# A change to a kernel

A Trainium2 kernel in raw Bass for eight cores. Each change is traced through the code before it is run; then its result is given, and at the end why.

## The inputs

From the reference program:

~~~python
kernel_name = 'mk_adj_preln_d2_adj_r2_28f679'
~~~

The reference program's inputs, by name, type and shape, before any split over the cores:

~~~text
x: float32 [3327, 512]
adj: float32 [3327, 3327]
L0_gnn_weight: float32 [512, 512]
L0_gnn_bias: float32 [512]
L1_gnn_rel_pair_index: int32 [10000, 2]
L1_gnn_Wq: float32 [512, 512]
L1_gnn_bq: float32 [512]
L1_gnn_Wk: float32 [512, 512]
L1_gnn_bk: float32 [512]
~~~

## The kernel

This version passes the check below. Parts that the changes do not touch are left out, as marked.

~~~python
from contextlib import ExitStack
import concourse.bass as bass
import concourse.mybir as mybir
import numpy as np
ALU = mybir.AluOpType
ACT = mybir.ActivationFunctionType
AX = mybir.AxisListType
F32 = mybir.dt.float32
F16 = mybir.dt.float16
BF16 = mybir.dt.bfloat16
I32 = mybir.dt.int32
U32 = mybir.dt.uint32
CORES = 8
P = 128
BANK = 512
N, D = 3327, 512
C = D // P
T = -(-N // P)
NP = T * P
R = -(-N // CORES)
BLOCKS = [(b, min(P, R - b)) for b in range(0, R, P)]
FIRST_ROWS = [min(c * R, N - R) for c in range(CORES)]
HEADS = 8
DK = D // HEADS
PAIRS = 10000
EPS = 1e-5
PARTS = 4
PART_ROWS = P // PARTS
PART_COLS = D // PARTS
assert BLOCKS[-1][1] == PART_ROWS
MASKED = 1e30
SELF_SCORE = 1e-7
GROUP = P
GROUPS = NP // GROUP
H_SCALE = 8.0
ADJ_SCALE = 256.0
G_SCALE = 0.5
W_SCALE = 64.0
def spans(sizes):
    firsts = [sum(sizes[:k]) for k in range(len(sizes))]
    return list(zip(firsts, sizes)), [k for k, n in enumerate(sizes) for _ in range(n)]
LOADS, LOAD_OF = spans([1] * 8 + [2] * 9)
STEPS, STEP_OF = spans([1] * 8 + [2] * 9)
LEAD = 3
COUNTS = {9: (0, 2), 10: (2, 2), 11: (4, 2), 13: (6, 2), 14: (8, 2)}
LATE_COUNTS = [(10, 9), (19, 7)]
CHUNKS = [*COUNTS.values(), *LATE_COUNTS]
RING = 8
H_RING = 4
WARM_UP = 16
W_LOAD = 11
W_STEP = 11
W_OPS = 2
assert (len(STEPS) - W_STEP) * W_OPS == 3 * C
assert all(sum(n for _, n in parts) == T for parts in (LOADS, STEPS, CHUNKS))
def gnn_kernel(nc, dram):
    with ExitStack() as ctx:
        own = {
            "x1": ctx.enter_context(nc.sbuf_tensor("x1_own", [P, len(BLOCKS), D], F32)),
            "h2": ctx.enter_context(nc.sbuf_tensor("h2_own", [P, len(BLOCKS), D], F32)),
            "x1_last": ctx.enter_context(nc.sbuf_tensor("x1_last", [P, PART_COLS], F32)),
            "h2_last": ctx.enter_context(nc.sbuf_tensor("h2_last", [P, PART_COLS], F32)),
            "rstd": ctx.enter_context(nc.sbuf_tensor("rstd_own", [P, len(BLOCKS)], F32)),
            "flag": ctx.enter_context(nc.sbuf_tensor("flag", [1, 1], I32)),
        }
        psum = ctx.enter_context(nc.psum_tensor("psum", [P, 8, BANK], F32))
        own["h2_acc"] = [psum[:, bank, :] for bank in (2, 3, C)]
        stored = [ctx.enter_context(nc.semaphore(f"stored{b}")) for b in range(len(BLOCKS))]
        flag_made = ctx.enter_context(nc.semaphore("flag_made"))
        unpacked = ctx.enter_context(nc.semaphore("unpacked"))
        h2_kept = ctx.enter_context(nc.semaphore("h2_kept"))
        engines = (nc.sync, nc.gpsimd, nc.scalar, nc.vector, nc.tensor)
        finish_rows = own_rows(nc, dram, own, psum, stored, flag_made, ctx)
        for engine in engines:
            engine.br("rows_end")
        with nc.body("general_path"):
            for engine in engines:
                for b in range(len(BLOCKS)):
                    engine.wait_ge(stored[b], 16)
            last = len(BLOCKS) - 1
            for b in range(last):
                nc.vector.tensor_scalar(own["h2"][:, b, :], own["h2_acc"][b], own["rstd"][:, b:b + 1], None, ALU.mult)
            ins = nc.vector.tensor_scalar(own["h2_last"][:], own["h2_last"][:], own["rstd"][:, last:], None, ALU.mult)
            ins.then_inc(h2_kept, 1)
            for engine in engines:
                engine.wait_ge(h2_kept, 1)
            for name in ("x1", "h2"):
                for q in range(PARTS):
                    nc.sync.dma_start(own[name][0:PART_ROWS, len(BLOCKS) - 1, q * PART_COLS:(q + 1) * PART_COLS],
                                      own[name + "_last"][q * PART_ROWS:(q + 1) * PART_ROWS, :]).then_inc(unpacked, 16)
            for engine in engines:
                engine.wait_ge(unpacked, 16 * 2 * PARTS)
            with ExitStack() as full:
                h2_all = full.enter_context(nc.sbuf_tensor("h2_all", [P, T, D], F32))
                kT = full.enter_context(nc.sbuf_tensor("kT", [P, C, NP], F32))
                all_keys(nc, dram, psum, h2_all, kT)
                attention(nc, dram, own, psum, h2_all, kT, stored)
            nc.br("rows_done")
        nc.switch_bb("rows_end")
        finish_rows()
        for engine in engines:
            engine.wait_ge(flag_made, 1)
        ones_found = nc.values_load(own["flag"][0:1, 0:1], min_val=0, max_val=2 * P * T * R,
                                     skip_runtime_bounds_check_because="it is a sum over elements of adj")
        for engine in engines:
            engine.br_cond(ones_found > 0, "general_path", "rows_done")
        nc.switch_bb("rows_done")
        for b in range(len(BLOCKS)):
            nc.sync.wait_ge(stored[b], 16)
def own_rows(nc, dram, own, psum, stored, flag_made, ctx):
    with ExitStack() as buffers:
        def sb(name, shape, dt):
            return buffers.enter_context(nc.sbuf_tensor(name, shape, dt))
        def sem(name):
            return ctx.enter_context(nc.semaphore(name))
        x1, h2, flag = own["x1"], own["h2"], own["flag"]
# ... lines 117 to 122 left out
        g_hi = sb("g_hi", [P, C, R], F16)
        g_lo = sb("g_lo", [P, C, R], F16)
        w_raw = sb("w_raw", [P, C, D], F32)
        w_hi = sb("w_hi", [P, C, D], F16)
        w_lo = sb("w_lo", [P, C, D], F16)
        bias = sb("bias", [P, D], F32)
        rows_out = sb("rows_out", [P, len(BLOCKS) - 1, D], F32)
        x1_last, h2_last = own["x1_last"], own["h2_last"]
        bias_last = sb("bias_last", [P, PART_COLS], F32)
        rows_last = sb("rows_last", [P, PART_COLS], F32)
        spread_last = sb("spread_last", [P, 6], F32)
        own_part = sb("own_part", [P, PARTS, 6], F32)
        spread_parts = sb("spread_parts", [P, PARTS + 1, 6], F32)
        same_row = sb("same_row", [P, P], F32)
        SETS = T + len(BLOCKS)
        bn6 = sb("bn6", [P, SETS, 2, 6], F32)
        mv = sb("mv", [P, SETS, 2], F32)
        turn = sb("turn", [P, T, 2], F32)
        rstd = sb("rstd", [P, T], F32)
        line = sb("line", [P, T, 2], F32)
        minus_mean = sb("minus_mean", [P, len(BLOCKS)], F32)
        rstd_own = own["rstd"]
        minus_half = sb("minus_half", [P, max(n for _, n in STEPS)], F32)
# ... lines 146 to 152 left out
        h32 = [psum[:, C + k, :] for k in range(H_RING)]
        flag_acc = psum[0:1, 0, 0:1]
        h2_acc = own["h2_acc"]
        LAST = len(BLOCKS) - 1
        ROW_ORDER = [0, 1, LAST, 2]
        PLACE = {b: k for k, b in enumerate(ROW_ORDER)}
        HALF_COLS = [slice(0, D // 2), slice(D // 2, D)]
        HALF_ROWS = [slice(0, R // 2), slice(R // 2, R)]
        last_product = psum[:, C + LAST, 0:PART_COLS]
        spread_acc = psum[:, 1, 0:(PARTS + 1) * 6]
        def part(q):
            return slice(q * PART_ROWS, (q + 1) * PART_ROWS), slice(q * PART_COLS, (q + 1) * PART_COLS)
        def product(b):
            return psum[:, C + b, :]
        x_in = [sem(f"x_in{g}") for g in range(len(LOADS))]
        adj_in = [sem(f"adj_in{g}") for g in range(len(LOADS))]
        w_in = sem("w_in")
        bias_in = sem("bias_in")
        last_in = sem("last_in")
        part_zeroed = sem("part_zeroed")
        own_part_made = sem("own_part_made")
# ... lines 174 to 179 left out
        var_done = sem("var_done")
        eps_zeroed = sem("eps_zeroed")
        eps_laid = sem("eps_laid")
        scale_laid = sem("scale_laid")
        mean_turned = sem("mean_turned")
        rstd_done = sem("rstd_done")
# ... lines 186 to 198 left out
        w_hi_made = sem("w_hi_made")
        w_lo_made = sem("w_lo_made")
        bias_added = sem("bias_added")
        product_done = sem("product_done")
        link = sem("dve_link")
        h2_made = sem("h2_made")
        rows_made = [sem(f"rows_made{b}") for b in range(len(BLOCKS))]
        act_counted = sem("act_counted")
        act_warm = sem("act_warm")
        last_done = sem("last_done")
        ones_summed = sem("ones_summed")
        ones_total = sem("ones_total")
        def load_first_x(engine, half):
            cols = HALF_COLS[half]
            engine.dma_start(x[:, 0, cols], dram["x_own"][:, 0, cols]).then_inc(x_in[0], 16)
        def load_first_adj(engine, half):
            cols = HALF_ROWS[half]
            engine.dma_start(adjT[:, 0, cols], dram["adjT_own"][:, 0, cols]).then_inc(adj_in[0], 16)
        def load_x(g):
            first, n = LOADS[g]
            nc.sync.dma_start(x[:, first:first + n, :], dram["x_own"][:, first:first + n, :]).then_inc(x_in[g], 16)
        def load_adj(g):
            first, n = LOADS[g]
            nc.sync.dma_start(adjT[:, first:first + n, :], dram["adjT_own"][:, first:first + n, :]
                              ).then_inc(adj_in[g], 16)
        def sync_loads(sp):
# ... lines 225 to 235 left out
            for q in range(PARTS):
                of, cols = part(q)
                sp.dma_start(x1_last[of, :], dram["x_own"][0:PART_ROWS, LAST, cols]).then_inc(last_in, 16)
                sp.dma_start(bias_last[of, :], dram["b0"].rearrange("(a d) -> a d", a=1)[:, cols].broadcast_to(
                    [PART_ROWS, PART_COLS])).then_inc(last_in, 16)
        def store_block(engine, b):
            first, rows = BLOCKS[b]
            engine.wait_ge(rows_made[b], 1)
            engine.dma_start(dram["out"][first:first + rows, :], rows_out[0:rows, b, :]).then_inc(stored[b], 16)
        def sync_stores(sp):
            store_block(sp, 0)
            first, rows = BLOCKS[-1]
            sp.wait_ge(rows_made[LAST], 1)
            sp.dma_start(dram["out"][first:first + rows, :].rearrange("r (q j) -> q r j", q=PARTS), rows_last[:]
                         ).then_inc(stored[LAST], 16)
            store_block(sp, 1)
        def scales(pool, s):
            t, n = STEPS[s]
            of = slice(t, t + n)
            pool.wait_ge(var_done, s + 1)
            nc.gpsimd.tensor_scalar(turn[:, of, 1], mv[:, of, 0], -H_SCALE, 1.0, ALU.mult, ALU.mult
                                    ).then_inc(mean_turned, 1)
            nc.gpsimd.tensor_tensor(rstd[:, of], mv[:, of, 1], minus_half[:, 0:n], ALU.pow).then_inc(rstd_done, 1)
            pool.wait_ge(mean_turned, s + 1)
            pool.wait_ge(rstd_done, s + 1)
            nc.gpsimd.tensor_tensor(line[:, of, :], turn[:, of, :],
                                    rstd[:, of].rearrange("p (n a) -> p n a", a=1).broadcast_to([P, n, 2]), ALU.mult
                                    ).then_inc(stat_done, 1)
        def row_scales(pool, b):
            pool.wait_ge(var_done, len(STEPS) + PLACE[b] + 1)
            if b < LAST:
                nc.gpsimd.tensor_scalar(minus_mean[:, b:b + 1], mv[:, T + b, 0:1], -1.0, 1.0, ALU.mult, ALU.mult
                                        ).then_inc(mean_turned, 1)
            nc.gpsimd.tensor_tensor(rstd_own[:, b:b + 1], mv[:, T + b, 1:2], minus_half[:, 0:1], ALU.pow
                                    ).then_inc(rstd_done, 1)
        def pool_tiles(pool):
            def split_weight(k, part):
                if part == 0:
                    pool.wait_ge(w_in, 16)
                    nc.gpsimd.tensor_scalar(w_raw[:, k, :], w_raw[:, k, :], W_SCALE, 1.0, ALU.mult, ALU.mult
                                            ).then_inc(w_scaled, 1)
                elif part == 1:
                    pool.wait_ge(w_scaled, k + 1)
                    nc.gpsimd.tensor_scalar(w_hi[:, k, :], w_raw[:, k, :], 1.0, 1.0, ALU.mult, ALU.mult
                                            ).then_inc(w_hi_made, 1)
                else:
                    pool.wait_ge(w_hi_made, k + 1)
                    nc.gpsimd.tensor_tensor(w_lo[:, k, :], w_raw[:, k, :], w_hi[:, k, :], ALU.subtract
                                            ).then_inc(w_lo_made, 1)
            nc.gpsimd.memset(minus_half[:], -0.5).then_inc(half_made, 1)
            nc.gpsimd.memset(same_row[:], 0.0).then_inc(same_row_made, 1)
            for k, d in enumerate(range(1 - PARTS, PARTS)):
                pool.wait_ge(same_row_made, k + 1)
                nc.gpsimd.affine_select(out=same_row[:], in_=same_row[:], compare_op=ALU.not_equal, fill=1.0,
                                        base=d * PART_ROWS, pattern=[[-1, P]], channel_multiplier=1
                                        ).then_inc(same_row_made, 1)
            nc.gpsimd.memset(turn[:, :, 0], H_SCALE).then_inc(scale_laid, 1)
            pool.wait_ge(half_made, 1)
            pool.wait_ge(scale_laid, 1)
            for s in range(len(STEPS)):
                scales(pool, s)
                for i in range((s - W_STEP) * W_OPS, (s - W_STEP + 1) * W_OPS):
                    if i >= 0:
                        split_weight(i // 3, i % 3)
            pool.wait_ge(bias_in, 16)
            for b in range(LAST):
                nc.gpsimd.tensor_tensor(x1[:, b, :], x[:, b, :], bias[:], ALU.add).then_inc(bias_added, 1)
            pool.wait_ge(last_in, 16 * 2 * PARTS)
            nc.gpsimd.tensor_tensor(x1_last[:], x1_last[:], bias_last[:], ALU.add).then_inc(bias_added, 1)
        def pool_rows(pool):
            for b in ROW_ORDER:
                row_scales(pool, b)
        act_counts = [0]
        def count_ones(act, chunk):
            first, n = chunk
            if act_counts[0] > 0:
                act.wait_ge(act_counted, act_counts[0])
            k = CHUNKS.index(chunk)
            nc.scalar.activation(sign[:, 0:n, :], adjT[:, first:first + n, :], ACT.Sign, bias=minus_limit[:],
                                 accum_out=ones_seen[:, k:k + 1]).then_inc(act_counted, 1)
            act_counts[0] += 1
        def act_tiles(act):
            def make_h(t):
                act.wait_ge(stat_done, STEP_OF[t] + 1)
                if t >= H_RING:
                    act.wait_ge(h_lo_made, STEP_OF[t - H_RING] + 1)
                nc.scalar.activation(h32[t % H_RING], x[:, t, :], ACT.Relu, bias=line[:, t, 1:2],
                                     scale=line[:, t, 0:1]).then_inc(h_made, 1)
            def ring_free(t, n):
                if t >= RING:
                    act.wait_ge(tile_used, STEP_OF[t + n - 1 - RING] + 1)
            def h_high(s):
                t, n = STEPS[s]
                ring_free(t, n)
                act.wait_ge(h_made, t + n - 1)
                bank, slot = C + t % H_RING, t % RING
                nc.scalar.activation(h_hi[:, slot:slot + n, :], psum[:, bank:bank + n, :], ACT.Copy
                                     ).then_inc(h_hi_made, 1)
            def adj_high(s):
                t, n = STEPS[s]
                ring_free(t, n)
                for g in range(LOAD_OF[t], LOAD_OF[t + n - 1] + 1):
                    act.wait_ge(adj_in[g], 16 if g > 0 else 16 * len(HALF_ROWS))
                slot = t % RING
                nc.scalar.activation(a_hi[:, slot:slot + n, :], adjT[:, t:t + n, :], ACT.Copy,
                                     scale=ADJ_SCALE).then_inc(a_hi_made, 1)
            load_first_x(act, 1)
            load_first_adj(act, 1)
            act.wait_ge(constants, 1)
            nc.scalar.activation(sign[:, 0, 0:1], ones[:], ACT.Copy)
            adj_high(0)
            act.wait_ge(stat_done, 1)
            nc.scalar.activation(h_hi[:, 0, :], x[:, 0, :], ACT.Relu, bias=line[:, 0, 1:2],
                                 scale=line[:, 0, 0:1]).then_inc(h_hi_made, 1)
# ... lines 350 to 356 left out
                    count_ones(act, COUNTS[s])
            count_ones(act, LATE_COUNTS[0])
            for c in range(C):
                act.wait_ge(g_done, c + 1)
                nc.scalar.activation(g_hi[:, c, :], g_acc[c], ACT.Copy,
                                     scale=G_SCALE / (ADJ_SCALE * H_SCALE)).then_inc(g_hi_made, 1)
        def act_rows(act):
            act.wait_ge(act_counted, len(CHUNKS) - 1)
            nc.scalar.activation(sign[:, 0, 0:1], ones[:], ACT.Copy).then_inc(act_warm, 1)
            act.wait_ge(act_warm, 1)
            for b in range(LAST):
                act.wait_ge(mean_turned, len(STEPS) + b + 1)
                nc.scalar.activation(h2_acc[b], x1[:, b, :], ACT.Relu, bias=minus_mean[:, b:b + 1]).then_inc(h2_made, 1)
                if b == 0:
                    count_ones(act, LATE_COUNTS[1])
            store_block(act, LAST - 1)
        def dve_tiles(dve):
            def x_spread(t):
                dve.wait_ge(x_in[LOAD_OF[t]], 16 if t > 0 else 16 * len(HALF_COLS))
                nc.vector.bn_stats(bn6[:, t, 0, :], x[:, t, :]).then_inc(spread_done, 1)
            def x_variances(s):
                first, n = STEPS[s]
                dve.wait_ge(spread_done, first + n)
                for k in range(first, first + n):
                    ins = nc.vector.bn_aggr(mv[:, k, :], bn6[:, k].rearrange("p a n -> p (a n)"))
                ins.then_inc(var_done, 1)
            def adj_low(s):
                t, n = STEPS[s]
                slot = t % RING
                dve.wait_ge(a_hi_made, s + 1)
                nc.vector.scalar_tensor_tensor(out=a_lo[:, slot:slot + n, :], in0=adjT[:, t:t + n, :],
                                               scalar=ADJ_SCALE, in1=a_hi[:, slot:slot + n, :], op0=ALU.mult,
                                               op1=ALU.subtract).then_inc(a_lo_made, 1)
            def first_h():
                dve.wait_ge(stat_done, 1)
                nc.vector.tensor_scalar(h32[0], x[:, 0, :], mv[:, 0, 0:1], line[:, 0, 0:1], ALU.subtract, ALU.mult
                                        ).then_inc(first_h_made, 1)
            def first_h_low():
                dve.wait_ge(h_hi_made, 1)
                dve.wait_ge(first_h_made, 1)
                nc.vector.scalar_tensor_tensor(out=h_lo[:, 0, :], in0=h32[0], scalar=0.0, in1=h_hi[:, 0, :],
                                               op0=ALU.max, op1=ALU.subtract).then_inc(h_lo_made, 1)
            def h_low(s):
                t, n = STEPS[s]
                bank, slot = C + t % H_RING, t % RING
                dve.wait_ge(h_hi_made, s + 1)
                dve.wait_ge(h_made, t + n - 1)
                nc.vector.tensor_tensor(h_lo[:, slot:slot + n, :], psum[:, bank:bank + n, :],
                                        h_hi[:, slot:slot + n, :], ALU.subtract).then_inc(h_lo_made, 1)
            nc.vector.memset(zeros[:], 0.0).then_inc(zeros_made, 1)
            nc.vector.memset(ones[:], 1.0)
            nc.vector.memset(minus_limit[:], 2.0 ** -24 - 1.0).then_inc(constants, 1)
            nc.vector.memset(bn6[:, :, 1, :], 0.0).then_inc(eps_zeroed, 1)
            nc.vector.memset(spread_parts[:, PARTS, :], 0.0).then_inc(eps_zeroed, 1)
            nc.vector.memset(own_part[:], 0.0).then_inc(part_zeroed, 1)
            dve.wait_ge(eps_zeroed, 2)
            nc.vector.memset(bn6[:, :, 1, 2], EPS * D)
            nc.vector.memset(spread_parts[:, PARTS, 2:3], EPS * D / PARTS).then_inc(eps_laid, 1)
            dve.wait_ge(part_zeroed, 1)
            for q in range(PARTS):
                ins = nc.vector.memset(own_part[part(q)[0], q, :], 1.0)
            ins.then_inc(own_part_made, 1)
            x_spread(0)
            dve.wait_ge(eps_laid, 1)
# ... lines 421 to 445 left out
        def dve_rows(dve):
            links = [0]
            def linked(ins):
                links[0] += 1
                ins.then_inc(link, 1)
                dve.wait_ge(link, links[0])
            def add_product(b):
                linked(nc.vector.scalar_tensor_tensor(out=x1[:, b, :], in0=product(b), scalar=1.0 / (G_SCALE * W_SCALE),
                                                      in1=x1[:, b, :], op0=ALU.mult, op1=ALU.add))
            def row_variances(b):
                dve.wait_ge(product_done, b + 1)
                add_product(b)
                linked(nc.vector.bn_stats(bn6[:, T + b, 0, :], x1[:, b, :]))
                nc.vector.bn_aggr(mv[:, T + b, :], bn6[:, T + b].rearrange("p a n -> p (a n)")).then_inc(var_done, 1)
            def add_rows(b):
                dve.wait_ge(h2_made, b + 1)
                dve.wait_ge(rstd_done, len(STEPS) + PLACE[b] + 1)
                nc.vector.scalar_tensor_tensor(out=rows_out[:, b, :], in0=h2_acc[b], scalar=rstd_own[:, b:b + 1],
                                               in1=x1[:, b, :], op0=ALU.mult, op1=ALU.add).then_inc(rows_made[b], 1)
            for c in range(C):
                dve.wait_ge(g_hi_made, c + 1)
                nc.vector.scalar_tensor_tensor(out=g_lo[:, c, :], in0=g_acc[c], scalar=G_SCALE / (ADJ_SCALE * H_SCALE),
                                               in1=g_hi[:, c, :], op0=ALU.mult,
                                               op1=ALU.subtract).then_inc(g_lo_made, 1)
            dve.wait_ge(bias_added, len(BLOCKS))
            row_variances(0)
            dve.wait_ge(last_done, 1)
            linked(nc.vector.scalar_tensor_tensor(out=x1_last[:], in0=last_product, scalar=1.0 / (G_SCALE * W_SCALE),
                                                  in1=x1_last[:], op0=ALU.mult, op1=ALU.add))
            linked(nc.vector.bn_stats(spread_last[:], x1_last[:]))
            dve.wait_ge(own_part_made, 1)
            nc.vector.tensor_tensor(spread_parts[:, 0:PARTS, :],
                                    spread_last[:].rearrange("p (a n) -> p a n", a=1).broadcast_to([P, PARTS, 6]),
                                    own_part[:], ALU.mult).then_inc(parts_spread, 1)
            add_rows(0)
            row_variances(1)
            dve.wait_ge(parts_joined, 1)
            nc.vector.bn_aggr(mv[:, T + LAST, :], spread_acc).then_inc(var_done, 1)
            dve.wait_ge(var_done, len(STEPS) + PLACE[LAST] + 1)
            linked(nc.vector.tensor_scalar(h2_last[:], x1_last[:], mv[:, T + LAST, 0:1], 0.0, ALU.subtract, ALU.max))
            row_variances(2)
            dve.wait_ge(act_counted, len(CHUNKS))
            nc.vector.tensor_reduce(ones_of_row[:], ones_seen[:], AX.X, ALU.add).then_inc(ones_summed, 1)
            dve.wait_ge(rstd_done, len(STEPS) + PLACE[LAST] + 1)
            nc.vector.scalar_tensor_tensor(out=rows_last[:], in0=h2_last[:], scalar=rstd_own[:, LAST:], in1=x1_last[:],
                                           op0=ALU.mult, op1=ALU.add).then_inc(rows_made[LAST], 1)
            add_rows(1)
            add_rows(2)
            dve.wait_ge(ones_total, 1)
            nc.vector.tensor_scalar(flag[0:1, 0:1], flag_acc, float(P * T * R), None, ALU.add).then_inc(flag_made, 1)
        def pe_products(pe):
            def times_high(t, c):
                hi = h_hi[:, t % RING, c * P:(c + 1) * P]
                nc.tensor.matmul(g_acc[c], hi, a_hi[:, t % RING, :], start=(t == 0), stop=False)
                nc.tensor.matmul(g_acc[c], hi, a_lo[:, t % RING, :], start=False, stop=False)
            def times_low(t, c):
                return nc.tensor.matmul(g_acc[c], h_lo[:, t % RING, c * P:(c + 1) * P], a_hi[:, t % RING, :],
                                        start=False, stop=(t == T - 1))
# ... lines 504 to 506 left out
            for s, (t, n) in enumerate(STEPS[:-1]):
# ... lines 508 to 513 left out
                for k in range(t, t + n):
                    for c in range(C):
                        mm = times_low(k, c)
                mm.then_inc(tile_used, 1)
            t, n = STEPS[-1]
            pe.wait_ge(h_hi_made, len(STEPS))
            pe.wait_ge(a_lo_made, len(STEPS))
            for c in range(C):
                for k in range(t, t + n):
                    times_high(k, c)
                if c == 0:
                    pe.wait_ge(h_lo_made, len(STEPS))
                for k in range(t, t + n):
                    mm = times_low(k, c)
                mm.then_inc(g_done, 1)
            pe.wait_ge(w_lo_made, C)
            def first_times_weight():
                of = slice(*BLOCKS[0])
                for k in range(C):
                    pe.wait_ge(g_hi_made, k + 1)
                    nc.tensor.matmul(product(0), g_hi[:, k, of], w_hi[:, k, :], start=(k == 0), stop=False)
                    nc.tensor.matmul(product(0), g_hi[:, k, of], w_lo[:, k, :], start=False, stop=False)
                    pe.wait_ge(g_lo_made, k + 1)
                    mm = nc.tensor.matmul(product(0), g_lo[:, k, of], w_hi[:, k, :], start=False, stop=(k == C - 1))
                mm.then_inc(product_done, 1)
            def high_times_weight(b):
                first, rows = BLOCKS[b]
                for k in range(C):
                    hi = g_hi[:, k, first:first + rows]
                    nc.tensor.matmul(product(b), hi, w_hi[:, k, :], start=(k == 0), stop=False)
                    nc.tensor.matmul(product(b), hi, w_lo[:, k, :], start=False, stop=False)
            def low_times_weight(b):
                first, rows = BLOCKS[b]
                for k in range(C):
                    mm = nc.tensor.matmul(product(b), g_lo[:, k, first:first + rows], w_hi[:, k, :], start=False,
                                          stop=(k == C - 1))
                mm.then_inc(product_done, 1)
            first_times_weight()
            first, rows = BLOCKS[LAST]
            for k in range(C):
                for g, w in ((g_hi, w_hi), (g_hi, w_lo), (g_lo, w_hi)):
                    for q in range(PARTS):
                        of, cols = part(q)
                        mm = nc.tensor.matmul(last_product[of, :], g[:, k, first:first + rows], w[:, k, cols],
                                              start=(k == 0 and w is w_hi and g is g_hi),
                                              stop=(k == C - 1 and g is g_lo))
            mm.then_inc(last_done, 1)
            high_times_weight(1)
            low_times_weight(1)
            pe.wait_ge(same_row_made, 2 * PARTS)
            pe.wait_ge(parts_spread, 1)
            nc.tensor.matmul(spread_acc, same_row[:], spread_parts[:].rearrange("p q n -> p (q n)"), start=True, stop=True
                             ).then_inc(parts_joined, 1)
            high_times_weight(2)
            low_times_weight(2)
            pe.wait_ge(constants, 1)
            pe.wait_ge(ones_summed, 1)
            nc.tensor.matmul(flag_acc, ones_of_row[:], ones[:], start=True, stop=True).then_inc(ones_total, 1)
        sync_loads(nc.sync)
        pool_tiles(nc.gpsimd)
        act_tiles(nc.scalar)
        dve_tiles(nc.vector)
        pe_products(nc.tensor)
        def finish_rows():
            sync_stores(nc.sync)
            pool_rows(nc.gpsimd)
            act_rows(nc.scalar)
            dve_rows(nc.vector)
        return finish_rows
def all_keys(nc, dram, psum, h2_all, kT):
    HALF = T // 2
    assert T % 2 == 0
    with ExitStack() as ctx:
        def sb(name, shape, dt):
            return ctx.enter_context(nc.sbuf_tensor(name, shape, dt))
        def sem(name):
            return ctx.enter_context(nc.semaphore(name))
# ... lines 591 to 596 left out
        bias = sb("all_bias", [P, D], F32)
# ... lines 598 to 601 left out
        mv = sb("all_mv", [P, 2], F32)
        var_eps = sb("all_var_eps", [P, 1], F32)
        minus_mean = sb("all_minus_mean", [P, 1], F32)
# ... lines 605 to 617 left out
        var_done = sem("all_var_done")
# ... lines 619 to 626 left out
        h2_made = sem("all_h2_made")
# ... lines 628 to 633 left out
        def _(sp):
# ... lines 635 to 637 left out
            sp.dma_start(bk[:], dram["bk"]).then_inc(inputs_in, 16)
            sp.dma_start(bias[:], dram["b0"].rearrange("(a d) -> a d", a=1).broadcast_to([P, D])).then_inc(inputs_in, 16)
            for j in range(GROUPS):
                for half in range(2):
                    if j + half > 0:
                        sp.wait_ge(half_used, 2 * j + half)
                    sp.dma_start(adjT[:], dram["adjT_all"][j, :, half * HALF:(half + 1) * HALF, :]).then_inc(half_in, 16)
                for t in range(j * GROUP // P, (j + 1) * GROUP // P):
                    if t > 0:
                        sp.wait_ge(h2_made, t)
                    sp.dma_start(row[:], dram["x_all"][:, t, :]).then_inc(row_in, 16)
        @block.gpsimd
        def _(pool):
# ... lines 651 to 656 left out
            def step(ins):
                steps[0] += 1
                ins.then_inc(pool_step, 1)
                pool.wait_ge(pool_step, steps[0])
            pool.wait_ge(ident_made, 1)
            for s in range(2 * T):
                pool.wait_ge(var_done, s + 1)
                nc.gpsimd.tensor_scalar(minus_mean[:], mv[:, 0:1], -1.0, 1.0, ALU.mult, ALU.mult)
                step(nc.gpsimd.tensor_scalar(var_eps[:], mv[:, 1:2], EPS, 1.0, ALU.add, ALU.mult))
                if s > 0:
                    if s <= T:
                        pool.wait_ge(h_made, s)
                    else:
                        pool.wait_ge(h2_made, s - T)
                step(nc.gpsimd.tensor_tensor(rstd[:], var_eps[:], minus_half[:], ALU.pow))
                nc.gpsimd.tensor_tensor(nmr[:], minus_mean[:], rstd[:], ALU.mult).then_inc(stat_done, 1)
        @block.scalar
        def _(act):
            for t in range(T):
                act.wait_ge(stat_done, t + 1)
                nc.scalar.activation(h[:, t, :], h[:, t, :], ACT.Relu, bias=nmr[:], scale=rstd[:]).then_inc(h_made, 1)
            for j in range(GROUPS):
                act.wait_ge(half_used, 2 * (j + 1))
                if j > 0:
                    act.wait_ge(row_done, j * GROUP // P)
                for c in range(C):
                    ins = nc.scalar.activation(gT[:, c, :], g_acc[c], ACT.Copy)
                ins.then_inc(g_kept, 1)
                for t in range(j * GROUP // P, (j + 1) * GROUP // P):
                    act.wait_ge(stat_done, T + t + 1)
                    nc.scalar.activation(h2_all[:, t, :], row[:], ACT.Relu, bias=nmr[:], scale=rstd[:]).then_inc(h2_made, 1)
                    act.wait_ge(h2_turned, t + 1)
                    if t > 0:
                        act.wait_ge(k_done, t)
                    nc.scalar.activation(h2T[:].rearrange("p c n -> p (c n)"), turned, ACT.Copy).then_inc(h2T_kept, 1)
        @block.vector
        def _(dve):
            def spreads(values, s):
                nc.vector.bn_stats(bn6[:], values).then_inc(spread, 1)
                dve.wait_ge(spread, s + 1)
                if s > 0:
                    dve.wait_ge(stat_done, s)
                nc.vector.bn_aggr(mv[:], bn6[:]).then_inc(var_done, 1)
                dve.wait_ge(var_done, s + 1)
            dve.wait_ge(x_in, 16)
            for t in range(T):
                spreads(h[:, t, :], t)
            dve.wait_ge(inputs_in, 16 * 4)
            for t in range(T):
                dve.wait_ge(row_in, 16 * (t + 1))
                nc.vector.tensor_tensor(row[:], row[:], bias[:], ALU.add).then_inc(x_added, 1)
                dve.wait_ge(x_added, t + 1)
                dve.wait_ge(row_done, t + 1)
                nc.vector.tensor_tensor(row[:], row_acc, row[:], ALU.add).then_inc(x1_made, 1)
                dve.wait_ge(x1_made, t + 1)
                spreads(row[:], T + t)
# ... lines 713 to 718 left out
        def _(pe):
# ... lines 720 to 722 left out
            for j in range(GROUPS):
                if j > 0:
                    pe.wait_ge(g_kept, j)
                for half in range(2):
                    pe.wait_ge(half_in, 16 * (2 * j + half + 1))
                    for c in range(C):
                        for n in range(HALF):
                            t = half * HALF + n
                            mm = nc.tensor.matmul(g_acc[c], h[:, t, c * P:(c + 1) * P], adjT[:, n, :], start=(t == 0),
                                                  stop=(t == T - 1))
                    mm.then_inc(half_used, 1)
                pe.wait_ge(g_kept, j + 1)
                for n in range(GROUP // P):
# ... lines 736 to 738 left out
                    for k in range(C):
                        mm = nc.tensor.matmul(row_acc, gT[:, k, n * P:(n + 1) * P], w0[:, k, :], start=(k == 0),
                                              stop=(k == C - 1))
                    mm.then_inc(row_done, 1)
                    pe.wait_ge(h2_made, t + 1)
                    if t > 0:
                        pe.wait_ge(h2T_kept, t)
                    for c in range(C):
                        mm = nc.tensor.transpose(turned[:, c * P:(c + 1) * P], h2_all[:, t, c * P:(c + 1) * P], ident[:])
                    mm.then_inc(h2_turned, 1)
                    pe.wait_ge(h2T_kept, t + 1)
                    if t > 0:
                        pe.wait_ge(k_kept, t)
                    for c in range(C):
                        for k in range(C):
                            mm = nc.tensor.matmul(k_acc[:, c * P:(c + 1) * P], wkT[:, k, c * P:(c + 1) * P], h2T[:, k, :],
                                                  start=(k == 0), stop=(k == C - 1))
                    mm.then_inc(k_done, 1)
def attention(nc, dram, own, psum, h2_all, kT, stored):
    ENTRY_ROWS = max(r for r in range(1, P + 1) if PAIRS % r == 0)
    ENTRY_COLS = PAIRS // ENTRY_ROWS
    COLS = [(c, min(BANK, NP - c)) for c in range(0, NP, BANK)]
    BATCHES = [(j, min(BANK // P, T - j)) for j in range(0, T, BANK // P)]
    assert R * N + PAIRS < 1 << 24
    with ExitStack() as ctx:
        def sb(name, shape, dt):
            return ctx.enter_context(nc.sbuf_tensor(name, shape, dt))
        def sem(name):
            return ctx.enter_context(nc.semaphore(name))
        x1, h2 = own["x1"], own["h2"]
# ... lines 769 to 787 left out
        listed_dram = nc.dram_tensor("listed_pairs", [R * N + PAIRS, 1], F32).ap()
        listed_rows = listed_dram[0:R * N, :].rearrange("(r c) a -> r (c a)", c=N)
        turned, q_acc, out_acc = psum[:, 0, :], psum[:, 1, :], psum[:, 4, :]
        def dots(head, k):
            return psum[:, 2 + (head * len(COLS) + k) % 2, :]
# ... lines 793 to 814 left out
        product_done = sem("att_product_done")
# ... lines 816 to 819 left out
        def _(sp):
# ... lines 821 to 829 left out
            for b, (first, rows) in enumerate(BLOCKS):
# ... lines 831 to 834 left out
                sp.wait_ge(result_made, b + 1)
                sp.wait_ge(stored[b], 16)
                sp.dma_start(dram["out"][first:first + rows, :], result[0:rows, :]).then_inc(result_stored, 16)
            sp.wait_ge(result_stored, 16 * len(BLOCKS))
# ... lines 839 to 858 left out
        @block.scalar
        def _(act):
            for b, (first, rows) in enumerate(BLOCKS):
                for head in range(HEADS):
                    act.wait_ge(top_made, b * HEADS + head + 1)
                    nc.scalar.activation(score[0:rows, :], score[0:rows, :], ACT.Exp, bias=minus_top[0:rows], scale=1.0,
                                         accum_out=total[0:rows]).then_inc(exp_done, 1)
        @block.vector
        def _(dve):
            links = [0]
            def linked(ins):
                links[0] += 1
                ins.then_inc(link, 1)
                dve.wait_ge(link, links[0])
            last = BLOCKS[-1][1]
            nc.vector.tensor_scalar(h2[0:last, len(BLOCKS) - 1, :], h2[0:last, len(BLOCKS) - 1, :], 0.0, None,
                                    ALU.max).then_inc(rectified, 1)
            nc.vector.memset(bias_of[:], 0.0)
            nc.vector.memset(scale_of[:], 0.0).then_inc(zeroed, 1)
# ... lines 878 to 992 left out
def build_program():
    nc = bass.Bass("TRN2", target_bir_lowering=False)
    shapes = {
        "x_own": ([P, T, D], F32), "adjT_own": ([P, T, R], F32), "w0": ([P, C, D], F32), "b0": ([D], F32),
        "x_all": ([P, T, D], F32), "adjT_all": ([GROUPS, P, T, GROUP], F32), "adj_own": ([R, N], F32),
        "own_nodes": ([P, len(BLOCKS) + 1], I32), "pairs": ([PAIRS, 2], I32), "wqT": ([P, C, D], F32),
        "bq": ([P, C], F32), "wkT": ([P, C, D], F32), "bk": ([P, C], F32),
    }
    dram = {n: nc.dram_tensor(n, s, dt, kind="ExternalInput").ap() for n, (s, dt) in shapes.items()}
    dram["out"] = nc.dram_tensor("out", [R, D], F32, kind="ExternalOutput").ap()
    gnn_kernel(nc, dram)
    return nc
def by_partition(a):
    return np.ascontiguousarray(a.reshape(-1, P, a.shape[1]).transpose(1, 0, 2))
# ... lines 1007 to 1022 left out
    for first in FIRST_ROWS:
# ... lines 1024 to 1033 left out
~~~

## The check

Each version is built for the chip and then run in the instruction-level simulator with its race detector on. The run must end, and the outputs must be finite and agree with the reference within bounds. A version can fail by a data race, a semaphore race, a deadlock, NaN or inf, wrong values, a read of memory that it has not written, or a refusal by the build. The simulator fills memory that was never written with NaN and refuses most reads of bytes that still belong to an earlier tile.

## Change 1, to the kernel above

~~~diff
--- before.py
+++ after.py
@@ -45,6 +45,7 @@
 COUNTS = {9: (0, 2), 10: (2, 2), 11: (4, 2), 13: (6, 2), 14: (8, 2)}
 LATE_COUNTS = [(10, 9), (19, 7)]
 CHUNKS = [*COUNTS.values(), *LATE_COUNTS]
+STORES = [1, 1, 2, 1]
 RING = 8
 H_RING = 4
 WARM_UP = 16
@@ -64,7 +65,7 @@
             "flag": ctx.enter_context(nc.sbuf_tensor("flag", [1, 1], I32)),
         }
         psum = ctx.enter_context(nc.psum_tensor("psum", [P, 8, BANK], F32))
-        own["h2_acc"] = [psum[:, bank, :] for bank in (2, 3, C)]
+        own["h2_acc"] = [own["h2"][:, 0, :], psum[:, 3, :], psum[:, C, :]]
         stored = [ctx.enter_context(nc.semaphore(f"stored{b}")) for b in range(len(BLOCKS))]
         flag_made = ctx.enter_context(nc.semaphore("flag_made"))
         unpacked = ctx.enter_context(nc.semaphore("unpacked"))
@@ -76,7 +77,7 @@
         with nc.body("general_path"):
             for engine in engines:
                 for b in range(len(BLOCKS)):
-                    engine.wait_ge(stored[b], 16)
+                    engine.wait_ge(stored[b], STORES[b] * 16)
             last = len(BLOCKS) - 1
             for b in range(last):
                 nc.vector.tensor_scalar(own["h2"][:, b, :], own["h2_acc"][b], own["rstd"][:, b:b + 1], None, ALU.mult)
@@ -106,7 +107,7 @@
             engine.br_cond(ones_found > 0, "general_path", "rows_done")
         nc.switch_bb("rows_done")
         for b in range(len(BLOCKS)):
-            nc.sync.wait_ge(stored[b], 16)
+            nc.sync.wait_ge(stored[b], STORES[b] * 16)
 def own_rows(nc, dram, own, psum, stored, flag_made, ctx):
     with ExitStack() as buffers:
         def sb(name, shape, dt):
@@ -136,6 +137,7 @@
         same_row = sb("same_row", [P, P], F32)
         SETS = T + len(BLOCKS)
         bn6 = sb("bn6", [P, SETS, 2, 6], F32)
+        bn6_halves = sb("bn6_halves", [P, 3, 6], F32)
         mv = sb("mv", [P, SETS, 2], F32)
         turn = sb("turn", [P, T, 2], F32)
         rstd = sb("rstd", [P, T], F32)
@@ -156,14 +158,18 @@
         LAST = len(BLOCKS) - 1
         ROW_ORDER = [0, 1, LAST, 2]
         PLACE = {b: k for k, b in enumerate(ROW_ORDER)}
+        H2_PLACE = PLACE
         HALF_COLS = [slice(0, D // 2), slice(D // 2, D)]
         HALF_ROWS = [slice(0, R // 2), slice(R // 2, R)]
         last_product = psum[:, C + LAST, 0:PART_COLS]
         spread_acc = psum[:, 1, 0:(PARTS + 1) * 6]
         def part(q):
             return slice(q * PART_ROWS, (q + 1) * PART_ROWS), slice(q * PART_COLS, (q + 1) * PART_COLS)
+        HALF_BANKS = [C + 2, 2]
         def product(b):
             return psum[:, C + b, :]
+        def half_product(half):
+            return psum[:, HALF_BANKS[half], 0:D // 2]
         x_in = [sem(f"x_in{g}") for g in range(len(LOADS))]
         adj_in = [sem(f"adj_in{g}") for g in range(len(LOADS))]
         w_in = sem("w_in")
@@ -242,13 +248,19 @@
             first, rows = BLOCKS[b]
             engine.wait_ge(rows_made[b], 1)
             engine.dma_start(dram["out"][first:first + rows, :], rows_out[0:rows, b, :]).then_inc(stored[b], 16)
+        def store_half(engine, half):
+            first, rows = BLOCKS[2]
+            cols = HALF_COLS[half]
+            engine.wait_ge(rows_made[2], half + 1)
+            engine.dma_start(dram["out"][first:first + rows, cols], rows_out[0:rows, 2, cols]).then_inc(stored[2], 16)
         def sync_stores(sp):
             store_block(sp, 0)
-            first, rows = BLOCKS[-1]
+            first, rows = BLOCKS[LAST]
             sp.wait_ge(rows_made[LAST], 1)
             sp.dma_start(dram["out"][first:first + rows, :].rearrange("r (q j) -> q r j", q=PARTS), rows_last[:]
                          ).then_inc(stored[LAST], 16)
             store_block(sp, 1)
+            store_half(sp, 1)
         def scales(pool, s):
             t, n = STEPS[s]
             of = slice(t, t + n)
@@ -263,9 +275,8 @@
                                     ).then_inc(stat_done, 1)
         def row_scales(pool, b):
             pool.wait_ge(var_done, len(STEPS) + PLACE[b] + 1)
-            if b < LAST:
-                nc.gpsimd.tensor_scalar(minus_mean[:, b:b + 1], mv[:, T + b, 0:1], -1.0, 1.0, ALU.mult, ALU.mult
-                                        ).then_inc(mean_turned, 1)
+            nc.gpsimd.tensor_scalar(minus_mean[:, b:b + 1], mv[:, T + b, 0:1], -1.0, 1.0, ALU.mult, ALU.mult
+                                    ).then_inc(mean_turned, 1)
             nc.gpsimd.tensor_tensor(rstd_own[:, b:b + 1], mv[:, T + b, 1:2], minus_half[:, 0:1], ALU.pow
                                     ).then_inc(rstd_done, 1)
         def pool_tiles(pool):
@@ -303,8 +314,18 @@
             pool.wait_ge(last_in, 16 * 2 * PARTS)
             nc.gpsimd.tensor_tensor(x1_last[:], x1_last[:], bias_last[:], ALU.add).then_inc(bias_added, 1)
         def pool_rows(pool):
-            for b in ROW_ORDER:
-                row_scales(pool, b)
+            row_scales(pool, 0)
+            pool.wait_ge(h2_made, H2_PLACE[0] + 1)
+            pool.wait_ge(rstd_done, len(STEPS) + PLACE[0] + 1)
+            nc.gpsimd.scalar_tensor_tensor(out=rows_out[:, 0, :], in0=h2_acc[0], scalar=rstd_own[:, 0:1],
+                                           in1=x1[:, 0, :], op0=ALU.mult, op1=ALU.add).then_inc(rows_made[0], 1)
+            row_scales(pool, 1)
+            row_scales(pool, LAST)
+            pool.wait_ge(h2_made, H2_PLACE[LAST] + 1)
+            pool.wait_ge(rstd_done, len(STEPS) + PLACE[LAST] + 1)
+            nc.gpsimd.scalar_tensor_tensor(out=rows_last[:], in0=h2_last[:], scalar=rstd_own[:, LAST:], in1=x1_last[:],
+                                           op0=ALU.mult, op1=ALU.add).then_inc(rows_made[LAST], 1)
+            row_scales(pool, 2)
         act_counts = [0]
         def count_ones(act, chunk):
             first, n = chunk
@@ -360,16 +381,20 @@
                 act.wait_ge(g_done, c + 1)
                 nc.scalar.activation(g_hi[:, c, :], g_acc[c], ACT.Copy,
                                      scale=G_SCALE / (ADJ_SCALE * H_SCALE)).then_inc(g_hi_made, 1)
+        def rectify(act, out, of, b):
+            act.wait_ge(mean_turned, len(STEPS) + PLACE[b] + 1)
+            nc.scalar.activation(out, of, ACT.Relu, bias=minus_mean[:, b:b + 1]).then_inc(h2_made, 1)
         def act_rows(act):
             act.wait_ge(act_counted, len(CHUNKS) - 1)
             nc.scalar.activation(sign[:, 0, 0:1], ones[:], ACT.Copy).then_inc(act_warm, 1)
             act.wait_ge(act_warm, 1)
-            for b in range(LAST):
-                act.wait_ge(mean_turned, len(STEPS) + b + 1)
-                nc.scalar.activation(h2_acc[b], x1[:, b, :], ACT.Relu, bias=minus_mean[:, b:b + 1]).then_inc(h2_made, 1)
-                if b == 0:
-                    count_ones(act, LATE_COUNTS[1])
-            store_block(act, LAST - 1)
+            rectify(act, h2_acc[0], x1[:, 0, :], 0)
+            count_ones(act, LATE_COUNTS[1])
+            rectify(act, h2_acc[1], x1[:, 1, :], 1)
+            rectify(act, h2_last[:], x1_last[:], LAST)
+            for cols in HALF_COLS:
+                rectify(act, h2_acc[2][:, cols], x1[:, 2, cols], 2)
+            store_half(act, 0)
         def dve_tiles(dve):
             def x_spread(t):
                 dve.wait_ge(x_in[LOAD_OF[t]], 16 if t > 0 else 16 * len(HALF_COLS))
@@ -408,9 +433,11 @@
             nc.vector.memset(minus_limit[:], 2.0 ** -24 - 1.0).then_inc(constants, 1)
             nc.vector.memset(bn6[:, :, 1, :], 0.0).then_inc(eps_zeroed, 1)
             nc.vector.memset(spread_parts[:, PARTS, :], 0.0).then_inc(eps_zeroed, 1)
+            nc.vector.memset(bn6_halves[:, 2, :], 0.0).then_inc(eps_zeroed, 1)
             nc.vector.memset(own_part[:], 0.0).then_inc(part_zeroed, 1)
-            dve.wait_ge(eps_zeroed, 2)
+            dve.wait_ge(eps_zeroed, 3)
             nc.vector.memset(bn6[:, :, 1, 2], EPS * D)
+            nc.vector.memset(bn6_halves[:, 2, 2:3], EPS * D)
             nc.vector.memset(spread_parts[:, PARTS, 2:3], EPS * D / PARTS).then_inc(eps_laid, 1)
             dve.wait_ge(part_zeroed, 1)
             for q in range(PARTS):
@@ -457,11 +484,12 @@
                 add_product(b)
                 linked(nc.vector.bn_stats(bn6[:, T + b, 0, :], x1[:, b, :]))
                 nc.vector.bn_aggr(mv[:, T + b, :], bn6[:, T + b].rearrange("p a n -> p (a n)")).then_inc(var_done, 1)
-            def add_rows(b):
-                dve.wait_ge(h2_made, b + 1)
+            def add_rows(b, cols, half):
+                dve.wait_ge(h2_made, H2_PLACE[b] + half + 1)
                 dve.wait_ge(rstd_done, len(STEPS) + PLACE[b] + 1)
-                nc.vector.scalar_tensor_tensor(out=rows_out[:, b, :], in0=h2_acc[b], scalar=rstd_own[:, b:b + 1],
-                                               in1=x1[:, b, :], op0=ALU.mult, op1=ALU.add).then_inc(rows_made[b], 1)
+                nc.vector.scalar_tensor_tensor(out=rows_out[:, b, cols], in0=h2_acc[b][:, cols],
+                                               scalar=rstd_own[:, b:b + 1], in1=x1[:, b, cols], op0=ALU.mult,
+                                               op1=ALU.add).then_inc(rows_made[b], 1)
             for c in range(C):
                 dve.wait_ge(g_hi_made, c + 1)
                 nc.vector.scalar_tensor_tensor(out=g_lo[:, c, :], in0=g_acc[c], scalar=G_SCALE / (ADJ_SCALE * H_SCALE),
@@ -477,20 +505,21 @@
             nc.vector.tensor_tensor(spread_parts[:, 0:PARTS, :],
                                     spread_last[:].rearrange("p (a n) -> p a n", a=1).broadcast_to([P, PARTS, 6]),
                                     own_part[:], ALU.mult).then_inc(parts_spread, 1)
-            add_rows(0)
             row_variances(1)
             dve.wait_ge(parts_joined, 1)
             nc.vector.bn_aggr(mv[:, T + LAST, :], spread_acc).then_inc(var_done, 1)
-            dve.wait_ge(var_done, len(STEPS) + PLACE[LAST] + 1)
-            linked(nc.vector.tensor_scalar(h2_last[:], x1_last[:], mv[:, T + LAST, 0:1], 0.0, ALU.subtract, ALU.max))
-            row_variances(2)
+            for half, cols in enumerate(HALF_COLS):
+                dve.wait_ge(product_done, 2 + half + 1)
+                linked(nc.vector.scalar_tensor_tensor(out=x1[:, 2, cols], in0=half_product(half),
+                                                      scalar=1.0 / (G_SCALE * W_SCALE), in1=x1[:, 2, cols],
+                                                      op0=ALU.mult, op1=ALU.add))
+                linked(nc.vector.bn_stats(bn6_halves[:, half, :], x1[:, 2, cols]))
+            nc.vector.bn_aggr(mv[:, T + 2, :], bn6_halves[:].rearrange("p a n -> p (a n)")).then_inc(var_done, 1)
             dve.wait_ge(act_counted, len(CHUNKS))
             nc.vector.tensor_reduce(ones_of_row[:], ones_seen[:], AX.X, ALU.add).then_inc(ones_summed, 1)
-            dve.wait_ge(rstd_done, len(STEPS) + PLACE[LAST] + 1)
-            nc.vector.scalar_tensor_tensor(out=rows_last[:], in0=h2_last[:], scalar=rstd_own[:, LAST:], in1=x1_last[:],
-                                           op0=ALU.mult, op1=ALU.add).then_inc(rows_made[LAST], 1)
-            add_rows(1)
-            add_rows(2)
+            add_rows(1, slice(0, D), 0)
+            for half, cols in enumerate(HALF_COLS):
+                add_rows(2, cols, half)
             dve.wait_ge(ones_total, 1)
             nc.vector.tensor_scalar(flag[0:1, 0:1], flag_acc, float(P * T * R), None, ALU.add).then_inc(flag_made, 1)
         def pe_products(pe):
@@ -548,6 +577,15 @@
                     mm = nc.tensor.matmul(product(b), g_lo[:, k, first:first + rows], w_hi[:, k, :], start=False,
                                           stop=(k == C - 1))
                 mm.then_inc(product_done, 1)
+            def half_times_weight(half):
+                first, rows = BLOCKS[2]
+                of, cols = slice(first, first + rows), HALF_COLS[half]
+                for k in range(C):
+                    nc.tensor.matmul(half_product(half), g_hi[:, k, of], w_hi[:, k, cols], start=(k == 0), stop=False)
+                    nc.tensor.matmul(half_product(half), g_hi[:, k, of], w_lo[:, k, cols], start=False, stop=False)
+                    mm = nc.tensor.matmul(half_product(half), g_lo[:, k, of], w_hi[:, k, cols], start=False,
+                                          stop=(k == C - 1))
+                mm.then_inc(product_done, 1)
             first_times_weight()
             first, rows = BLOCKS[LAST]
             for k in range(C):
@@ -564,8 +602,8 @@
             pe.wait_ge(parts_spread, 1)
             nc.tensor.matmul(spread_acc, same_row[:], spread_parts[:].rearrange("p q n -> p (q n)"), start=True, stop=True
                              ).then_inc(parts_joined, 1)
-            high_times_weight(2)
-            low_times_weight(2)
+            for half in range(len(HALF_COLS)):
+                half_times_weight(half)
             pe.wait_ge(constants, 1)
             pe.wait_ge(ones_summed, 1)
             nc.tensor.matmul(flag_acc, ones_of_row[:], ones[:], start=True, stop=True).then_inc(ones_total, 1)
~~~

### Trace

1. The hunks in order.
 - `STORES = [1, 1, 2, 1]` is new and scales the waits on `stored[b]` in the general path and at the end.
 - `h2_acc[0]` moves from PSUM bank 2 to `own["h2"][:, 0, :]` in SBUF. `h2_acc[1]` is bank 3 and `h2_acc[2]` is bank 4.
 - `bn6_halves` [P, 3, 6] is new, with two memsets and a third `eps_zeroed` increment.
 - `H2_PLACE`, `HALF_BANKS = [6, 2]` and `half_product` are new.
 - `store_half` is new. SP stores half 1 of block 2, ACT half 0.
 - `row_scales` now makes `minus_mean` for LAST too.
 - Pool gains two `scalar_tensor_tensor` instructions, for block 0 and for LAST.
 - ACT gains `rectify`, in the order 0, 1, LAST, 2 half 0, 2 half 1.
 - DVE loses `add_rows(0)`, the `h2_last` rectification and the `rows_last` sum. Its work on block 2 is done by halves.
 - PE replaces the block 2 product by `half_times_weight(0)` and `(1)`.

2. Numbers: T = 26, R = 416, BLOCKS = (0,128), (128,128), (256,128), (384,32), LAST = 3, and 17 steps. PLACE is {0:0, 1:1, 3:2, 2:3}. `product(0)` is bank 4, `product(1)` bank 5, `last_product` bank 7, `spread_acc` bank 1 and `flag_acc` bank 0.

3. `stored`: block 2 gets 16 from the ACT DMA and 16 from the SP DMA, 32 in total. The general path and the end both wait for `STORES[2] * 16` = 32, the full sum. Can attention's unchanged `sp.wait_ge(stored[b], 16)` pass on a partial count? SP has already passed 32 in the general path before it, so both DMAs have landed. The output overwrite is ordered.

4. `rows_made[2]`: DVE increments it to 1 after half 0 and to 2 after half 1. `engine.wait_ge(rows_made[2], half + 1)` gives ACT 1 and SP 2. Each DMA reads only its own 256 columns, 0:256 or 256:512, so ACT's store does not read what half 1 writes.

5. `var_done`: DVE brings it to 18 in `row_variances(0)`, 19 in `row_variances(1)`, 20 with the LAST aggregate and 21 with the halves aggregate. Pool waits for 17 + PLACE[b] + 1: 18, 19, 20, 21 in the order 0, 1, LAST, 2. `mean_turned` and `rstd_done` now both climb 18 to 21 in that order, and `rectify` waits for the same numbers.

6. `h2_made`: ACT increments 1 (block 0), 2 (block 1), 3 (LAST), 4 and 5 (block 2 halves). Pool waits for 1 and for H2_PLACE[3] + 1 = 3. DVE waits for 2, then for 3 + 0 + 1 = 4 and 3 + 1 + 1 = 5. Every number matches its producer.

7. Does the new Pool order close a cycle? Pool waits `h2_made` 1, which needs `mean_turned` 18, already issued by `row_scales(0)`. Its wait for 3 needs ACT's LAST rectification, which needs `mean_turned` 20, issued just before by `row_scales(pool, LAST)`. DVE's path to `var_done` 21 waits on PE and on nothing later of Pool. `act_counted` reaches 7 through `count_ones` after rectify 0. No cycle appears.

8. Statistics: each half counts 256 elements and the third group has zero counts with `EPS * D` in its sum of squares. The aggregate over 18 values divides by 512, so the variance carries EPS as in the whole-row form. `bn6_halves[:, 2, :]` is zeroed before `dve.wait_ge(eps_zeroed, 3)`, and three increments exist. The epsilon memset precedes the one that increments `eps_laid`, on which DVE waits; the halves' own statistics are linked. All 18 values are written.

9. PE halves: the `product_done` increments are 1, 2, 3, 4, and DVE waits for 3 and 4. Bank 2 held `g_acc` data presumably (its definition is left out); `first_times_weight` waits for `g_lo_made` up to 4, after the DVE and ACT reads. While PE writes half 1 in bank 2, DVE reads half 0 in bank 6: different banks. Each group starts with `start=(k == 0)` in its own bank, so neither clears the other's bits. These are clean.

10. Pool operands: `h2_acc[0]` is SBUF now, as are `h2_last`, `x1`, `x1_last`, `rows_out` and `rstd_own`. The PSUM page of the Trainium skill forbids PSUM to GpSimd, and none is used. The printed passing code issues `tensor_scalar` and `tensor_tensor` on Pool but never `scalar_tensor_tensor`; whether the build takes it there, the Trainium skill does not say. The `rstd_own` read is covered by explicit waits for `rstd_done` 18 and 20.

11. General path: DVE multiplies `own["h2"][:, 0, :]` in place. Pool's read finished before `rows_made[0]` and `stored[0]`, on which DVE waits. `h2_last` holds ACT's rectified value with the same meaning as before.

12. Now PSUM bank 4, `h2_acc[2]`. ACT runs `for cols in HALF_COLS: rectify(act, h2_acc[2][:, cols], x1[:, 2, cols], 2)`. Both halves write the same 2 KiB bank, columns 0:256 then 256:512, on all 128 partitions. Both wait only for `mean_turned` 21, so the second starts right after the first. DVE's `add_rows(2, cols, 0)` waits for `h2_made` 4 and `rstd_done` 21, then reads `h2_acc[2][:, 0:256]`, also bank 4.

13. Does anything hold ACT's second write until DVE's first read ends, or DVE's first read until `h2_made` 5? ACT's only wait in the second `rectify` is `mean_turned` 21, already met. DVE's half 0 wait is 4, not 5. The `rows_made[2]` wait comes in `store_half(act, 0)`, after both rectifications. So ACT's write of columns 256:512 and DVE's read of columns 0:256 are unordered in one bank and in all four quadrants. The PSUM page of the Trainium skill says such an ACT write and DVE read collide even at disjoint columns, and asks for a semaphore guard by bank × quadrant.

14. Is the overlap plausible in time? ACT's half 1 begins when half 0 ends, which is the increment that releases DVE. DVE may still be in `add_rows(1, ...)` on bank 3; if it is idle by then, its bank 4 read starts during ACT's 256-column write. The old form wrote the whole of bank 4 once and increased `h2_made` afterwards, so the pair did not exist. The split creates it.

15. Remaining: bank 4 was read as `product(0)` by DVE before `var_done` 18, long before ACT writes. Bank 3 is written once by ACT and read at `h2_made` 2. Bank 0 for the flag comes after `ones_summed`. Growth of SBUF is 72 bytes per partition.

16. Weighing: counts, values and waits agree. The fault found is the unordered ACT write and DVE read of bank 4 between the two halves of block 2. A smaller risk is a build refusal of Pool's `scalar_tensor_tensor`, and another is that the detector reports only accesses that really overlap in the simulated timing. The forecast is a PSUM bank conflict, reported as a data race.

Verdict before the run: it fails with a data race (chance of passing: 32 in 100).

### Result

The version was refused by the build.

~~~text
ValueError: I-8457: Engine Pool is invalid for TensorScalarPtr instruction. Must be DVE. A scalar_tensor_tensor runs only on the Vector engine (DVE), and the compiler refuses the program. Use nc.vector.scalar_tensor_tensor
  line 1041, in build_program: gnn_kernel(nc, dram)
  line 101, in gnn_kernel: finish_rows()
  line 617, in finish_rows: pool_rows(nc.gpsimd)
  line 320, in pool_rows: nc.gpsimd.scalar_tensor_tensor(out=rows_out[:, 0, :], in0=h2_acc[0], scalar=rstd_own[:, 0:1],
~~~

## Trying a fix

The message says that Pool cannot run the TensorScalarPtr instruction behind `scalar_tensor_tensor`. Line 320 is the block 0 sum that change 1 moved into `pool_rows`; the build stops there, and the `rows_last` sum for LAST repeats the slip. A repair keeps both sums on Pool, as two `tensor_tensor` instructions each: a product with `rstd_own` broadcast along the row, as `scales` does with `rstd`, then the sum. A semaphore must order the second after the first. This avoids a pointer scalar, which may meet the same refusal. Steps 12 and 13 also hold: ACT writes the second half of bank 4 unordered with DVE's read of the first. Placing `h2_acc[2]` in SBUF, as the change did for `h2_acc[0]`, removes that pair and keeps the halves.

~~~diff
--- before.py
+++ after.py
@@ -66,5 +66,5 @@
         }
         psum = ctx.enter_context(nc.psum_tensor("psum", [P, 8, BANK], F32))
-        own["h2_acc"] = [own["h2"][:, 0, :], psum[:, 3, :], psum[:, C, :]]
+        own["h2_acc"] = [own["h2"][:, 0, :], psum[:, 3, :], own["h2"][:, 2, :]]
         stored = [ctx.enter_context(nc.semaphore(f"stored{b}")) for b in range(len(BLOCKS))]
         flag_made = ctx.enter_context(nc.semaphore("flag_made"))
@@ -208,4 +208,5 @@
         product_done = sem("product_done")
         link = sem("dve_link")
+        pool_scaled = sem("pool_scaled")
         h2_made = sem("h2_made")
         rows_made = [sem(f"rows_made{b}") for b in range(len(BLOCKS))]
@@ -318,12 +319,18 @@
             pool.wait_ge(h2_made, H2_PLACE[0] + 1)
             pool.wait_ge(rstd_done, len(STEPS) + PLACE[0] + 1)
-            nc.gpsimd.scalar_tensor_tensor(out=rows_out[:, 0, :], in0=h2_acc[0], scalar=rstd_own[:, 0:1],
-                                           in1=x1[:, 0, :], op0=ALU.mult, op1=ALU.add).then_inc(rows_made[0], 1)
+            nc.gpsimd.tensor_tensor(rows_out[:, 0, :], h2_acc[0], rstd_own[:, 0:1].broadcast_to([P, D]), ALU.mult
+                                    ).then_inc(pool_scaled, 1)
+            pool.wait_ge(pool_scaled, 1)
+            nc.gpsimd.tensor_tensor(rows_out[:, 0, :], rows_out[:, 0, :], x1[:, 0, :], ALU.add
+                                    ).then_inc(rows_made[0], 1)
             row_scales(pool, 1)
             row_scales(pool, LAST)
             pool.wait_ge(h2_made, H2_PLACE[LAST] + 1)
             pool.wait_ge(rstd_done, len(STEPS) + PLACE[LAST] + 1)
-            nc.gpsimd.scalar_tensor_tensor(out=rows_last[:], in0=h2_last[:], scalar=rstd_own[:, LAST:], in1=x1_last[:],
-                                           op0=ALU.mult, op1=ALU.add).then_inc(rows_made[LAST], 1)
+            nc.gpsimd.tensor_tensor(rows_last[:], h2_last[:], rstd_own[:, LAST:].broadcast_to([P, PART_COLS]), ALU.mult
+                                    ).then_inc(pool_scaled, 1)
+            pool.wait_ge(pool_scaled, 2)
+            nc.gpsimd.tensor_tensor(rows_last[:], rows_last[:], x1_last[:], ALU.add
+                                    ).then_inc(rows_made[LAST], 1)
             row_scales(pool, 2)
         act_counts = [0]
~~~

Pool then issues only operations it already uses here, and `pool_scaled` reaches 1 and 2 just as it waits for them. The stores still start from `rows_made`, raised by the final sums. The second half of block 2 is written in SBUF on columns that DVE's first read does not touch, and the general path scales it in place. One more semaphore and the two-dimensional broadcast are small risks; an ordering fault behind left-out lines weighs more. Chance of passing: 85 in 100.

The patched version passed the check.

The run confirms that the build takes both Pool sums as `tensor_tensor` pairs and that the check passes; the patched version was not run on a chip. The patch cures the refusal and keeps both sums on Pool, giving up the fused form and the PSUM place of `h2_acc[2]`. That move was tested only with the rest, so its need is not proven by a run. Apart from the refused `scalar_tensor_tensor`, no printed run tried to move these sums with a pointer scalar on Pool.

## Why change 1 failed

The deciding rule comes from the message: a `scalar_tensor_tensor` runs only on the Vector engine. Operand shapes, memory and semaphore counts play no part. In the passing kernel these sums were `nc.vector.scalar_tensor_tensor` calls, inside `add_rows(0)` and for `rows_last`, so the engine protected them. The bank 4 pair of steps 12 and 13 was never run in a version that builds.

On a chip. The build refuses this version, so no program exists and nothing reaches a chip.

The trace in hindsight. Step 10 reached the right instruction and left open whether the build takes it on Pool. Step 16 then ranked it as "a smaller risk", and its forecast of a bank conflict reported as a data race was wrong: the version was refused before it could run. No step gave a ground for that ranking: operands that lie in SBUF do not show that Pool accepts the instruction.

The printed code gave a warning. In the printed passing kernel the arithmetic calls on Pool are `tensor_scalar` and `tensor_tensor`, while every printed `scalar_tensor_tensor` is on `nc.vector`. The diff moves the fused form to Pool at two places. That pattern does not prove the refusal, but a build refusal comes before any schedule, so this question had to rank above the bank conflict of steps 12 to 14, which needs a program to exist.

The access pair in those steps follows from the code: `rectify` waits only for `mean_turned` 21, and `add_rows(2, cols, 0)` only for `h2_made` 4 and `rstd_done` 21. It was a sound suspicion but could not be met first. The patched version removes the pair, so its pass does not show whether the check would have reported it. The counts in steps 3 to 6 recount correctly.

To carry over. When a change moves an instruction to another engine, check that the new engine accepts the instruction itself, not only that its operands are in a memory the engine can reach, before weighing any race. A `scalar_tensor_tensor` has to stay on `nc.vector`.
